# A change to a kernel

A Trainium2 kernel in raw Bass. Each change is traced through the code before it is run; then its result is given, and at the end why.

## The inputs

From the reference program:

~~~python
kernel_name = 'mk_perceiver_d2_seqx_r4_e1a62c'
~~~

The reference program's inputs, by name, type and shape:

~~~text
x: float32 [32, 32, 512]
ctx_512: float32 [32, 257, 128]
L0_xattn_Wq: float32 [2048, 512]
L0_xattn_w_kc_q: float32 [16, 128, 384]
L0_xattn_w_kc_kv: float32 [16, 128, 128]
L0_xattn_W_qr: float32 [16, 384, 64]
L0_xattn_W_kr: float32 [16, 128, 64]
L0_xattn_Wo: float32 [512, 2048]
L0_attn_Wq: float32 [512, 512]
L0_attn_bq: float32 [512]
L0_attn_Wk: float32 [512, 64]
L0_attn_bk: float32 [64]
L0_attn_Wv: float32 [512, 64]
L0_attn_bv: float32 [64]
L0_attn_Wo: float32 [512, 512]
L0_attn_bo: float32 [512]
L0_ffn_SU_ug: float32 [512]
L0_ffn_SU_dp: float32 [2048]
L0_ffn_Wscale_ug: float32 [4096]
L0_ffn_Wscale_dp: float32 [512]
L0_ffn_W_up: float32 [2048, 512]
L0_ffn_W_gate: float32 [2048, 512]
L0_ffn_W_down: float32 [512, 2048]
L1_xattn_Wq: float32 [2048, 512]
L1_xattn_w_kc_q: float32 [16, 128, 384]
L1_xattn_w_kc_kv: float32 [16, 128, 128]
L1_xattn_W_qr: float32 [16, 384, 64]
L1_xattn_W_kr: float32 [16, 128, 64]
L1_xattn_Wo: float32 [512, 2048]
L1_attn_w_qkv: float32 [512, 1536]
L1_attn_w_out: float32 [512, 512]
L1_attn_q_gamma: float32 [32]
L1_attn_k_gamma: float32 [32]
L1_ffn_gate_weight: float32 [32, 512]
L1_ffn_gate_up_proj: float32 [32, 384, 512]
L1_ffn_down_proj: float32 [32, 512, 192]
L1_ffn_layer_alpha: float32 []
~~~

## The kernel

This version passes the check below. Parts that the changes do not touch are left out, as marked.

~~~python
from contextlib import ExitStack
import numpy as np
import concourse.bass as bass
from concourse import mybir
ALU = mybir.AluOpType
ACT = mybir.ActivationFunctionType
F32 = mybir.dt.float32
F32R = mybir.dt.float32r
U32 = mybir.dt.uint32
AX_X = mybir.AxisListType.X
P = 128
BANK = 512
B, S, D = 32, 32, 512
TOK = B * S
NT = TOK // P
BPT = P // S
KD = D // P
L, DC = 257, 128
LC = (L - 1) // P
XH, XK, DCQ, RR = 16, 128, 384, 64
# ... lines 21 to 33 left out
OUT_HEADS = 4
GROUPS = XH // OUT_HEADS
SLOT = 2560
NSLOT = 3
# ... lines 38 to 49 left out
    def wait_ge(self, signal, n):
        value = signal.base + n
        if n > 0 and self.passed.get(id(signal.sem), 0) < value:
            self.e.wait_ge(signal.sem, value)
            self.passed[id(signal.sem)] = value
# ... lines 55 to 66 left out
    return tuple(v[index] for v in pair)
# ... lines 68 to 71 left out
class Shared:
# ... lines 73 to 77 left out
        self.psum = lambda first, n=1: banks[:, first:first + n, :].rearrange("p a n -> p (a n)")
# ... lines 79 to 94 left out
        self.normed = take("normed", 0)
# ... lines 96 to 123 left out
    def normalise(self, dve, g, use):
# ... lines 125 to 127 left out
        dve.e.tensor_scalar(self.xn[use % 3][:], self.x[:, i, :], self.moments[:, i, 0:1], self.rstd[:, i:i + 1],
                            ALU.subtract, ALU.mult).then_inc(self.normed.sem, 1)
    def turn(self, pe, g, use, bank):
        pe.wait_ge(self.ident_landed, 16)
        pe.wait_ge(self.normed, g + 1)
# ... lines 133 to 136 left out
class Weights:
    def __init__(self, sh, k, ap, src, n):
        self.sh, self.k, self.ap, self.src, self.n = sh, k, ap, src, n
    def load(self, sp):
        if self.k >= NSLOT:
            for signal, n in self.sh.w_free[self.k - NSLOT]:
                sp.wait_ge(signal, n)
        sp.e.dma_start(self.ap[:, 0:self.n], self.src[:, 0:self.n]).then_inc(self.sh.w_landed[self.k % NSLOT].sem, 16)
    def landed(self, eng):
        eng.wait_ge(self.sh.w_landed[self.k % NSLOT], 16 * (self.k // NSLOT + 1))
class Stage:
    def __init__(self, sh, number, left):
        self.sh, self.g0, self.left = sh, NT * number, left
# ... lines 150 to 167 left out
    def next_root(self, pool, i):
        self.sh.root(pool, self.g0 + NT + i)
class LatentAttention(Stage):
    def __init__(self, sh, name, number, left, arena):
        super().__init__(sh, number, left)
        self.name, self.arena = name, arena
        self.after = None
        self.q = self.sb("q", [P, self.HELD, 2, GROUPS, BANK], F32R)
        self.far = sh.nc.dram_tensor(f"{name}_far", (P, 2, NT - self.HELD, GROUPS, BANK), F32, kind="Internal").ap()
    def sb(self, n, shape, dt=F32, arena=None):
        return (arena or self.arena).enter_context(self.sh.nc.sbuf_tensor(f"{self.name}_{n}", shape, dt))
    def queries_done(self, eng):
        for signal, n in self.queries:
            eng.wait_ge(signal, n)
    def query_signals(self):
        take = self.take
        self.hi_set, self.lo_set = take("q0_set", 3 * XH), take("q1_set", 3 * XH)
        self.queries = [(self.hi_set, 3 * XH), (self.lo_set, 3 * XH)]
        self.sent_far, self.sent_next = take("expert_landed0", 32 * GROUPS), take("expert_landed1", 16 * GROUPS)
    def attention_memory(self):
# ... lines 188 to 193 stand in the diff
        self.kv = [sb(f"kv{i}", [P, 3, DC]) for i in range(self.NKV)]
        self.kT = [tuple(sb(f"kT_{v}{i}", [P, LC * P], F32R) for v in ("hi", "lo")) for i in range(2)]
# ... lines 196 to 202 stand in the diff
        self.tabs_landed = take("rope_landed", 32)
        self.folded = take("folded", XH)
        self.wn_hi, self.wn_lo = take("wn_set", XH), take("norm_sum", XH)
        self.q_back = [take(f"expert_landed{2 + n}", 16 * GROUPS * len(range(self.HELD + n, NT, 2))) for n in range(2)]
        self.rope = take("rope", 5 * B)
        self.kT_made = take("kT_made", B)
        self.kT_hi, self.kT_lo = take("kT_set", 2 * B), take("squared", B)
        self.scored = take("scored", 2 * B)
        self.peak = take("peak", 3 * B)
        self.exped = take("exped", 5 * B)
        self.weighed = take("weighed", 3 * B)
        self.prob_turned = take("prob_turned", 2 * B)
        self.pT_hi = take("pT_hi", 2 * B)
        self.pT_lo = take("pT_lo", 2 * B)
        self.kv_split = take("kv_split", 2 * B)
        self.mixed = take("mixed", B)
        self.ctx_hi, self.ctx_lo = take("ctx_set", B), take("copied", B)
        self.projected = take("projected", BPT * NT)
        self.x_set = take("x_set", NT)
        self.ends = [(self.x_set, NT)]
# ... lines 223 to 237 stand in the diff
    def out_bank(self, i):
        return self.c_bank if i == NT - 1 else self.o_bank
    def by_head(self, ap, n):
# ... lines 241 to 261 left out
        for (out, a, b), (hi, _, _) in zip(self.query_places(1, h, t), self.query_places(0, h, t)):
# ... lines 263 to 281 left out
        at = b % BPT * P
        return self.q[:, self.slot(b // BPT), v, :, at:at + P]
    def of_head(self, i, v, h):
# ... lines 285 to 292 stand in the diff
            if o >= 0 and o // BPT + self.HELD < NT:
                self.take_back(sp, o)
    def take_back(self, sp, o):
        i, g = o // BPT + self.HELD, o % BPT
        sp.wait_ge(self.sent_far, 32 * GROUPS)
        sp.wait_ge(self.sent_next, 16 * GROUPS)
# ... lines 299 to 301 left out
    def taken_back(self, eng, i):
        n = i - self.HELD
        if n >= 0:
            eng.wait_ge(self.q_back[n % 2], 16 * GROUPS * (n // 2 + 1))
    def first_context(self, sp):
        self.keys_free(sp)
        sp.e.dma_start(self.kcos[:].rearrange("p a n -> p (a n)"), self.sh.d["kcos"]).then_inc(self.tabs_landed.sem, 16)
        sp.e.dma_start(self.ksin[:].rearrange("p a n -> p (a n)"), self.sh.d["ksin"]).then_inc(self.tabs_landed.sem, 16)
        self.load_context(sp, 0)
        self.load_context(sp, 1)
    def load_context(self, sp, b):
        raw, landed, ctx = self.craw[b % 2], self.c_landed[b % 2], self.sh.d["ctx"]
        if b >= 2:
            sp.wait_ge(self.rope, 5 * (b - 2) + 3)
        for c in range(LC):
            sp.e.dma_start(raw[:, c, :], ctx[b, c * P:(c + 1) * P, :]).then_inc(landed.sem, 16)
        sp.e.dma_start(raw[:, LC, :], ctx[b, L - 1:L, :].to_broadcast([P, DC])).then_inc(landed.sem, 16)
    def first_keys(self, pool):
        self.keys_free(pool)
        self.rotate_keys(pool, 0)
        self.rotate_keys(pool, 1)
    def pool_attention(self, pool):
        for b in range(B + self.LAG_VALUES + BPT):
            t = b - self.LAG_TURN
            if 0 <= t < B:
                kv, (hi, lo) = self.kv[t % self.NKV], self.kvs[t % 2]
# ... lines 328 to 330 left out
                pool.e.tensor_tensor(lo[:], kv[:, 0:LC, :], hi[:], ALU.subtract).then_inc(self.kv_split.sem, 1)
            if b + 2 < B:
                self.rotate_keys(pool, b + 2)
# ... lines 334 to 341 stand in the diff
        pool.wait_ge(self.c_landed[b % 2], 48 * (b // 2 + 1))
        pool.wait_ge(self.kv_split, 2 * (b - self.NKV + 1))
        pool.wait_ge(self.kT_made, b - self.NKV + 1)
# ... lines 345 to 347 left out
        pool.e.tensor_tensor(rot[:, :, 0:hw], raw[:, :, hw:DC], self.ksin[:, :, 0:hw], ALU.mult).then_inc(self.rope.sem, 1)
        pool.e.tensor_tensor(rot[:, :, hw:DC], raw[:, :, 0:hw], self.ksin[:, :, hw:DC], ALU.mult).then_inc(self.rope.sem, 1)
        pool.wait_ge(self.rope, 5 * b + 3)
        pool.e.tensor_tensor(dst[:], dst[:], rot[:], ALU.add).then_inc(self.rope.sem, 1)
        pool.wait_ge(self.rope, 5 * b + 4)
# ... lines 353 to 362 stand in the diff
                self.turn_keys(pe, b + 1)
            if b < B:
                self.score(pe, b)
            if 0 <= b - self.LAG_VALUES < B:
                self.mix(pe, b - self.LAG_VALUES)
            if self.FIRST + b < XH:
                self.folds_kept(pe, self.FIRST + b)
                self.fold_out(pe, self.FIRST + b, self.o_bank)
            if 0 <= b - self.LAG_TURN < B:
                self.turn_probs(pe, b - self.LAG_TURN)
            if b >= self.LAG_VALUES + BPT:
                o = b - self.LAG_VALUES - BPT
# ... lines 375 to 377 left out
    def fold_out(self, pe, h, bank):
        weights, at = self.out_w[h // OUT_HEADS], (h % OUT_HEADS) * OUT_PACK
# ... lines 380 to 426 left out
    def project_out(self, pe, i, part):
# ... lines 428 to 431 left out
        self.folds_kept(pe, XH)
        heads = range(OUT_HEADS * part, OUT_HEADS * (part + 1))
        accumulate(pe, self.out_bank(i), [p for h in heads for p in parts(
# ... lines 435 to 441 stand in the diff
        for b in range(B + self.LAG_VALUES + BPT):
            if b + 1 < B:
                self.keep_keys(act, b + 1)
            if b < B:
                self.exponent(act, b)
            if self.FIRST + b < XH:
                self.keep_folded(act, self.FIRST + b, self.o_bank)
            t = b - self.LAG_TURN
            if 0 <= t < B:
# ... lines 451 to 454 left out
            if 0 <= b - self.LAG_VALUES < B:
                self.keep_context(act, b - self.LAG_VALUES)
            o = b - self.LAG_VALUES - BPT + 1
# ... lines 458 to 463 left out
    def keep_folded(self, act, h, bank):
        act.wait_ge(self.folded, h + 1)
        act.e.copy(self.wn[0][:, h, :], bank).then_inc(self.wn_hi.sem, 1)
# ... lines 467 to 473 left out
    def exponent(self, act, b):
        dst, (neg, sums, tail) = self.prob[b % 3], (self.small[b % 4][:, n, :] for n in (1, 2, 3))
        act.wait_ge(self.peak, 3 * b + 3)
        if b == 0:
            act.wait_ge(self.sent_next, 16 * GROUPS)
        if b == 1:
            act.wait_ge(self.sent_far, 32 * GROUPS)
# ... lines 481 to 486 left out
    def vector_attention(self, dve):
        self.queries_done(dve)
        for h in range(self.FIRST):
            self.folded_lo(dve, h, self.fold_bank_of(h))
# ... lines 491 to 498 stand in the diff
                self.find_peak(dve, b)
            if 0 <= b - 1 < B:
                self.weigh(dve, b - 1)
            if 0 <= t < B:
                for c in range(LC):
# ... lines 504 to 509 stand in the diff
                self.after.halves_lo(dve, o - self.LAST)
            if o >= 0 and o % BPT == BPT - 1:
# ... lines 512 to 517 left out
    def folded_lo(self, dve, h, bank):
        hi, lo = cut(self.wn, slice(None), h)
        dve.wait_ge(self.wn_hi, h + 1)
        dve.e.tensor_tensor(lo, bank, hi, ALU.subtract).then_inc(self.wn_lo.sem, 1)
    def keys_lo(self, dve, b):
        hi, lo = self.kT[b % 2]
        dve.wait_ge(self.kT_hi, 2 * b + 2)
        dve.e.tensor_tensor(lo[:], self.k_bank[:, 0:LC * P], hi[:], ALU.subtract).then_inc(self.kT_lo.sem, 1)
    def context_lo(self, dve, b):
        dve.wait_ge(self.ctx_hi, b + 1)
        dve.e.scalar_tensor_tensor(out=self.of_batch(b, 1), in0=self.c_bank.rearrange("p (g n) -> p g n", g=GROUPS),
                                   scalar=self.last_key[:, b % self.NLAST:b % self.NLAST + 1], in1=self.of_batch(b, 0),
                                   op0=ALU.add, op1=ALU.subtract).then_inc(self.ctx_lo.sem, 1)
# ... lines 531 to 549 left out
class FoldedQueries(LatentAttention):
    PAIRS = XH // 2
    AHEAD, ASKED = NT // 2, NT // 2 + 2
    def __init__(self, sh, name, number, left, arena):
        super().__init__(sh, name, number, left, arena)
        self.cols, self.width = columns(L0_PACK)
        n = self.PAIRS
# ... lines 557 to 563 stand in the diff
            self.kr = [tuple(sb(f"kr_{v}{i}", [P, 2 * DC], F32R) for v in ("hi", "lo")) for i in range(2)]
            self.qr = [tuple(sb(f"qr_{v}{i}", [P, BANK], F32R) for v in ("hi", "lo")) for i in range(2)]
        self.h_hi, self.h_lo = take("h_hi", NT), take("h_lo", NT)
        self.folded1, self.folded3, self.t1_set = take("fold1", n), take("fold3", n), take("t1_set", n)
        self.mq_hi, self.mq_lo = take("mq_hi", n), take("mq_lo", n)
        self.kr_hi, self.kr_lo = take("kr_hi", n), take("kr_lo", n)
        self.asked, self.widened = take("asked", 2 * n), take("wide_again", 2 * n)
        self.qr_hi, self.qr_lo = take("qr_hi", 2 * n), take("qr_lo", 2 * n)
# ... lines 572 to 588 left out
    def load_first(self, sp):
        x = self.sh.x
        for i in range(NT):
# ... lines 592 to 594 left out
            if i == self.AHEAD - 1:
                self.head_w[0].load(sp)
    def sync(self, sp):
        self.load_first(sp)
        for g in range(1, self.PAIRS):
            if g == NSLOT:
                self.first_context(sp)
            if g == 6:
                self.send(sp, 0)
            self.head_w[g].load(sp)
# ... lines 605 to 618 stand in the diff
        self.begin(eng)
    def tensor(self, pe):
        self.begin(pe)
        n = self.PAIRS
# ... lines 623 to 652 left out
    def fold_1(self, pe, g):
        bank = self.fold_bank(0)
        self.head_w[g].landed(pe)
        pe.wait_ge(self.t1_set, g)
# ... lines 657 to 661 left out
    def fold_3(self, pe, g):
        bank, wq = self.fold_bank(1), self.w(g, "wq")
        pe.wait_ge(self.t1_set, g + 1)
        pe.wait_ge(self.mq_hi, g)
        pe.wait_ge(self.mq_lo, g)
# ... lines 667 to 672 left out
    def ask(self, pe, g, t):
        pe.wait_ge(self.mq_hi, g + 1)
        pe.wait_ge(self.mq_lo, g + 1)
        pe.wait_ge(self.h_hi, (t + 1) * NT // 2)
        pe.wait_ge(self.h_lo, (t + 1) * NT // 2)
        pe.wait_ge(self.qr_hi, 2 * (g - 1) + t + 1)
        pe.wait_ge(self.qr_lo, 2 * (g - 1) + t + 1)
        accumulate(pe, self.ask_bank(t), [p for k in range(KD) for p in parts(
            cut(self.mq[g % 2], slice(None), slice(k * P, (k + 1) * P)), self.tokens(k, t))]).then_inc(self.asked.sem, 1)
    def widen(self, pe, g, t):
# ... lines 683 to 685 left out
        pe.wait_ge(self.qr_hi, n + 1)
        pe.wait_ge(self.qr_lo, n + 1)
# ... lines 688 to 728 left out
    def keep_fold(self, act, g):
        act.wait_ge(self.folded1, g + 1)
        act.wait_ge(self.folded3, g - 1)
        act.e.copy(self.t1[g % 2][:], self.fold_bank(0)[:, 0:2 * RR]).then_inc(self.t1_set.sem, 1)
    def mq_high(self, act, g):
        act.wait_ge(self.folded3, g + 1)
        act.wait_ge(self.asked, 2 * (g - 1))
        act.e.copy(self.mq[g % 2][0][:], self.fold_bank(1)).then_inc(self.mq_hi.sem, 1)
# ... lines 737 to 739 left out
    def qr_high(self, act, g, t):
        act.wait_ge(self.asked, 2 * g + t + 1)
        act.wait_ge(self.widened, 2 * (g - 1) + t + 1)
        act.e.copy(self.qr[t][0][:], self.ask_bank(t)).then_inc(self.qr_hi.sem, 1)
# ... lines 744 to 781 left out
    def rows_lo(self, dve, i):
        dve.wait_ge(self.h_hi, i + 1)
        dve.e.tensor_tensor(self.hT[1][:, :, i * P:(i + 1) * P], self.rows_bank(i).rearrange("p (k n) -> p k n", k=KD),
                            self.hT[0][:, :, i * P:(i + 1) * P], ALU.subtract).then_inc(self.h_lo.sem, 1)
    def mq_low(self, dve, g):
        hi, lo = self.mq[g % 2]
        dve.wait_ge(self.mq_hi, g + 1)
        dve.e.tensor_tensor(lo[:], self.fold_bank(1), hi[:], ALU.subtract).then_inc(self.mq_lo.sem, 1)
    def qr_low(self, dve, g, t):
        hi, lo = self.qr[t]
        dve.wait_ge(self.qr_hi, 2 * g + t + 1)
        dve.e.tensor_tensor(lo[:], self.ask_bank(t), hi[:], ALU.subtract).then_inc(self.qr_lo.sem, 1)
# ... lines 794 to 797 left out
    def gpsimd(self, pool):
# ... lines 799 to 801 left out
        for g in range(self.PAIRS):
            hi, lo = self.kr[g % 2]
            pool.wait_ge(self.kr_hi, g + 1)
            pool.e.tensor_tensor(lo[:], self.w(g, "kr").rearrange("p e n -> p (e n)"), hi[:], ALU.subtract).then_inc(self.kr_lo.sem, 1)
# ... lines 806 to 808 left out
class RotatedQueries(LatentAttention):
    def __init__(self, sh, name, number, left, arena, left_early):
# ... lines 811 to 813 left out
        self.units = [(h, t) for h in range(XH) for t in range(2)]
# ... lines 815 to 818 left out
            self.qh = [tuple(sb(f"qh_{v}{i}", [P, BANK], F32R) for v in ("hi", "lo")) for i in range(2)]
            self.turn_part = [sb(f"turn_part{i}", [P, 2, BANK]) for i in range(2)]
            self.y = [sb(f"y{i}", [P, QC, BANK]) for i in range(3)]
            self.ws = [tuple(sb(f"ws_{v}{i}", [P, KD * XK + DCQ], F32R) for v in ("hi", "lo")) for i in range(2)]
            self.cosq, self.sinq = sb("cosq", [P, QC, P]), sb("sinq", [P, QC, P])
            self.hT = tuple(sb(f"hT_{v}", [P, KD, TOK], F32R) for v in ("hi", "lo"))
# ... lines 825 to 828 left out
        self.u_made, self.u_set = take("u_made", XH), take("u_set", XH)
        self.asked, self.qh_hi, self.qh_lo = take("asked", n), take("qh_hi", n), take("qh_lo", n)
        self.pair_wide, self.rest_wide = take("pair_wide", n), take("rest_wide", n)
        self.swapped = take("swapped", 2 * n)
        self.sin_set, self.cos_set = take("sin_set", 2 * n), take("cos_set", 2 * n)
# ... lines 834 to 836 left out
        self.head_w = [sh.add_weights(sh.d[f"{name}_heads"][h], self.width,
                                      [(self.u_made, h + 1), (self.ws_hi, h + 1), (self.wq_lo, h + 1),
                                       (self.kcq_lo, h + 1)]) for h in range(XH)]
        self.swap = [sh.add_rows([(self.rest_set, k + 1)]) for k in range(n)]
        self.attention_memory()
    ASK, SMALL = 3, 7
# ... lines 843 to 847 left out
    def tokens(self, k, t):
        return cut(self.hT, slice(None), k, slice(t * BANK, (t + 1) * BANK))
    def sync(self, sp):
        for h in range(XH):
# ... lines 852 to 867 stand in the diff
    def begin_early(self, eng):
        for signal, n in self.left_early:
            eng.wait_ge(signal, n)
# ... lines 871 to 900 left out
    def ask(self, pe, k):
# ... lines 902 to 906 left out
        if k >= 3 and k % 2:
            pe.wait_ge(self.u_set, (k - 3) // 2 + 1)
        pe.wait_ge(self.ws_hi, h + 1)
        pe.wait_ge(self.wq_lo, h + 1)
        accumulate(pe, self.sh.psum(self.ASK), [p for c in range(KD) for p in parts(
            cut(self.ws[h % 2], slice(None), slice(c * XK, (c + 1) * XK)), self.tokens(c, t))]).then_inc(self.asked.sem, 1)
    def fold_u(self, pe, h):
        bank, asked = self.sh.psum(self.ASK), min(2 * h + 3, len(self.units))
        self.head_w[h].landed(pe)
        pe.wait_ge(self.qh_hi, asked)
        pe.wait_ge(self.qh_lo, asked)
# ... lines 918 to 921 left out
    def widen(self, pe, k):
        h, t = self.units[k]
        if k >= 2:
            pe.wait_ge(self.sin_set, 2 * (k - 1))
            pe.wait_ge(self.cos_set, 2 * (k - 1))
            pe.wait_ge(self.swapped, 2 * (k - 1))
# ... lines 928 to 937 left out
    def narrow(self, pe, k):
        h, t = self.units[k]
        pe.wait_ge(self.u_set, h + 1)
# ... lines 941 to 946 left out
    def scalar(self, act):
# ... lines 948 to 952 left out
        for i in range(NT):
            self.turned(act, i)
            act.e.copy(self.hT[0][:, :, i * P:(i + 1) * P],
# ... lines 956 to 960 left out
        n = len(self.units)
        for k in range(n):
# ... lines 963 to 965 left out
            act.e.copy(buf[0:hw, :], self.wide(k, 2)[hw:P, :]).then_inc(self.swapped.sem, 1)
            act.e.copy(buf[hw:P, :], self.wide(k, 2)[0:hw, :]).then_inc(self.swapped.sem, 1)
            if k % 2 and k // 2 + 2 < XH:
# ... lines 969 to 978 stand in the diff
        h, t = self.units[k]
        act.wait_ge(self.narrowed, k + 1)
        self.keep_query_hi(act, h, t, self.sh.psum(self.SMALL))
    def keep_u(self, act, h):
        act.wait_ge(self.u_made, h + 1)
        act.wait_ge(self.narrowed, 2 * (h - 1))
        act.e.copy(self.u[h % 2][:].rearrange("p c n -> p (c n)"),
                   self.sh.psum(self.ASK)[:, 0:QC * P]).then_inc(self.u_set.sem, 1)
# ... lines 987 to 990 left out
    def query_hi(self, act, k):
        act.wait_ge(self.asked, k + 1)
# ... lines 993 to 1017 left out
    def rows_lo(self, dve, i):
        dve.wait_ge(self.h_hi, i + 1)
        dve.e.tensor_tensor(self.hT[1][:, :, i * P:(i + 1) * P], self.sh.psum(i).rearrange("p (k n) -> p k n", k=KD),
                            self.hT[0][:, :, i * P:(i + 1) * P], ALU.subtract).then_inc(self.h_lo.sem, 1)
# ... lines 1022 to 1025 left out
    def turn_sines(self, dve, k):
# ... lines 1027 to 1029 left out
        for c in range(2):
            dve.e.tensor_tensor(self.by_tile(self.turn_part[k % 2][:, 1 - c, :], 1), self.by_tile(self.wide(k, c), 1),
                                self.table(self.sinq[:, c:c + 1], 1), ALU.mult).then_inc(self.sin_set.sem, 1)
    def turn_cosines(self, dve, k):
        dve.wait_ge(self.narrowed, k - 2)
        for c, m in ((0, 2), (2, 1)):
            if c == 2:
                dve.wait_ge(self.rest_wide, k + 1)
                dve.wait_ge(self.swapped, 2 * k + 2)
            out = self.y[k % 3][:, c:c + m].rearrange("p c n -> p (c n)")
            dve.e.tensor_tensor(self.by_tile(out, m), self.by_tile(self.wide(k, c, m), m),
                                self.table(self.cosq[:, c:c + m], m), ALU.mult).then_inc(self.cos_set.sem, 1)
    def query_lo(self, dve, k):
        hi, lo = self.qh[k % 2]
        dve.wait_ge(self.qh_hi, k + 1)
        dve.e.tensor_tensor(lo[:], self.sh.psum(self.ASK), hi[:], ALU.subtract).then_inc(self.qh_lo.sem, 1)
# ... lines 1046 to 1050 left out
    def gpsimd(self, pool):
        self.begin(pool)
        for k in range(len(self.units)):
            buf, y = self.sh.xn[self.swap[k] % 3], self.y[k % 3]
            pool.wait_ge(self.tabs, 32)
            pool.wait_ge(self.swapped, 2 * k + 2)
            pool.e.tensor_tensor(self.by_tile(buf[:], 1), self.by_tile(buf[:], 1), self.table(self.sinq[:, 2:3], 1),
                                 ALU.mult).then_inc(self.rest_sin.sem, 1)
            pool.wait_ge(self.sin_set, 2 * k + 2)
            pool.wait_ge(self.cos_set, 2 * k + 1)
# ... lines 1061 to 1063 left out
            pool.wait_ge(self.cos_set, 2 * k + 2)
# ... lines 1065 to 1074 left out
class SelfAttention(Stage):
    def __init__(self, sh, name, number, left, arena, groups, normed, left_early):
        super().__init__(sh, number, left)
        self.name, self.groups, self.normed, self.left_early = name, groups, normed, left_early
        self.tpg, self.kw, self.vw = AT // groups, groups * P, groups * P if normed else groups * DH
        kw, vw, take = self.kw, self.vw, self.take
        def sb(n, shape, dt=F32):
            return arena.enter_context(sh.nc.sbuf_tensor(f"{name}_{n}", shape, dt))
        def row_buffers(n):
            return [tuple(sb(f"hT_{v}{i}", [P, KD, P], F32R) for v in ("hi", "lo")) for i in n]
        def pair(key, shape):
            return [sb(f"{key}{w}", [P, *shape]) for w in range(2)]
        def halves(key, n):
            return tuple(sb(f"{key}_{v}", [P, KD, n], F32R) for v in ("hi", "lo"))
        self.w_q = halves("wq", D)
        if normed:
            self.sq, self.part_c, self.part_s = pair("sq", (D,)), pair("part_c", (AH, DH)), pair("part_s", (AH, DH))
            third, q_rows, late = row_buffers(range(2, 3)), [], []
# ... lines 1093 to 1100 stand in the diff
            self.gam = sb("gam", [P, 4, DH])
        else:
            self.bias = {key: sb(key, [P, n]) for key, n in (("bq", D), ("bk", kw), ("bv", vw), ("bo", D))}
        self.clear_early = [sb("kbd0", [P, groups, BPT, P])]
        kbd1, self.vbd = sb("kbd1", [P, groups, BPT, P]), [sb(f"vbd{i}", [P, BPT, groups, P]) for i in range(3)]
# ... lines 1106 to 1112 stand in the diff
        self.qTb, self.pr = late[0:2], late[2:4]
        self.pTb = [sb(f"pTb{i}", [P, AT, P]) for i in range(2)]
# ... lines 1115 to 1120 stand in the diff
        self.cleared = take("cleared", 5)
        self.w_hi = take("w_hi", 3)
        self.w_lo, self.wk_lo = take("w_lo", 2), take("wk_lo", 1)
        self.tabs_set = take("tabs_set", 2 if normed else 0)
        self.qkv_made = take("qkv_made", 3 * NT)
        if normed:
# ... lines 1127 to 1130 left out
            self.cos_set = take("qk_set", 2 * NT)
# ... lines 1132 to 1151 left out
        self.after = None
# ... lines 1153 to 1249 left out
    def halves_pool(self, pool):
# ... lines 1251 to 1254 left out
        pool.e.tensor_tensor(self.w_k[1][:], self.w[1].ap[:, 0:KD * self.kw].rearrange("p (k n) -> p k n", k=KD),
                             self.w_k[0][:], ALU.subtract).then_inc(self.wk_lo.sem, 1)
# ... lines 1257 to 1321 left out
    def project(self, pe, i):
        pe.wait_ge(self.h_hi, i + 1)
        pe.wait_ge(self.h_lo, i + 1)
        for which, (w_, n) in enumerate(((self.w_q, D), (self.w_k, self.kw), (self.w_v, self.vw))):
# ... lines 1326 to 1330 left out
            if i:
# ... lines 1332 to 1335 left out
                else:
                    pe.wait_ge(self.cos_set, 2 * (i - 1) + which + 1)
# ... lines 1338 to 1341 left out
        for which, what, n, turned in ((0, "q", AT, self.q_turned), (1, "k", self.groups, self.k_turned)):
# ... lines 1343 to 1409 left out
    def input_hi(self, act, i):
        self.turned(act, i)
        act.wait_ge(self.qkv_made, 3 * (i - 2))
        act.e.copy(self.hT[i % 3][0][:], self.sh.psum(7).rearrange("p (k n) -> p k n", k=KD)).then_inc(self.h_hi.sem, 1)
# ... lines 1414 to 1506 left out
    def input_lo(self, dve, i):
        hi, lo = self.hT[i % 3]
# ... lines 1509 to 1513 left out
        for which, (key, n) in enumerate((("bq", D), ("bk", self.kw), ("bv", self.vw))):
# ... lines 1515 to 1533 left out
    def turn_cosines(self, dve, i):
        for w in range(2):
# ... lines 1536 to 1539 left out
            dve.e.tensor_tensor(self.part_c[w][:], self.heads(self.sh.psum(w)), self.across(self.cosg[:, w, :]),
                                ALU.mult).then_inc(self.cos_set.sem, 1)
    def turn_and_norm(self, dve, i):
        for w in range(2):
            root = self.tiny[:, i, 2 + w, :].rearrange("p (h o) -> p h o", o=1).to_broadcast([P, AH, DH])
            dve.wait_ge(self.cos_set, 2 * i + w + 1)
# ... lines 1546 to 1583 left out
    def gpsimd(self, pool):
        self.begin(pool)
        for i in range(NT + 5):
            if i < NT and self.normed:
                hd = DH // 2
                for w in range(2):
# ... lines 1590 to 1594 left out
                    for lo, hi in ((0, hd), (hd, 0)):
                        pool.e.tensor_tensor(self.part_s[w][:, :, lo:lo + hd], q[:, :, hi:hi + hd],
                                             self.across(self.sing[:, w, lo:lo + hd]), ALU.mult).then_inc(self.turned_pool.sem, 1)
# ... lines 1598 to 1617 left out
class HadamardFfn(Stage):
# ... lines 1619 to 1621 left out
        self.after = None
        take = self.take
        def sb(n, shape, dt=F32):
            return arena.enter_context(sh.nc.sbuf_tensor(f"{name}_{n}", shape, dt))
# ... lines 1626 to 1633 left out
        self.ug = [tuple(sb(f"ug_{v}{i}", [P, KD * P], F32R) for v in ("hi", "lo")) for i in range(3)]
        self.sg = [sb(f"sg{i}", [P, TOK]) for i in range(2)]
        self.hT = tuple(sb(f"hT_{v}", [P, KD, TOK], F32R) for v in ("hi", "lo"))
# ... lines 1637 to 1735 left out
    def widen_and_down(self, pe):
        for n in range(2 * FC):
# ... lines 1738 to 1749 left out
            for t in range(2):
                self.hx_ready(pe, t)
                accumulate(pe, unit[:, t * BANK:(t + 1) * BANK], [p for k in range(KD) for p in parts(
                    cut(self.ug[n % 3], slice(None), slice(k * P, (k + 1) * P)),
                    cut(self.hT, slice(None), k, slice(t * BANK, (t + 1) * BANK)))]).then_inc(self.ug_made.sem, 1)
# ... lines 1755 to 1790 left out
    def rows_hi(self, act, i):
        act.wait_ge(self.h_summed, 4 * i + 4)
        act.e.copy(self.hT[0][:, :, i * P:(i + 1) * P], self.sums[i % 2]).then_inc(self.hx_hi.sem, 1)
# ... lines 1794 to 1800 left out
    def vector(self, dve):
# ... lines 1802 to 1812 left out
        done = 0
        for a in range(FC):
            done = self.sum_down(dve, done, False, self.down_dve)
# ... lines 1816 to 1865 left out
    def gpsimd(self, pool):
        self.begin(pool)
        self.split_up_lo(pool, 0)
        done = 0
        for a in range(FC):
# ... lines 1871 to 1873 left out
            done = self.sum_down(pool, done, True, self.down_pool)
# ... lines 1875 to 1877 left out
    def split_up_lo(self, pool, n):
        hi, lo = self.ug[n % 3]
        pool.wait_ge(self.ug_hi, n + 1)
        pool.e.tensor_tensor(lo[:], self.ug_source(n), hi[:], ALU.subtract).then_inc(self.ug_lo.sem, 1)
class Experts(Stage):
# ... lines 1883 to 1886 left out
    GU = KD * 2 * EI
    WCOLS = GU + 2 * D
    NW, NX, NY, AHEAD = 6, 6, 3, 5
    LAID, NLIM = NE + 4, 3
    NW_EARLY = 2
    def __init__(self, sh, name, number, left, arena, out, left_early):
# ... lines 1893 to 1895 left out
        def sb(n, shape, dt=F32):
            return arena.enter_context(sh.nc.sbuf_tensor(f"{name}_{n}", shape, dt))
        self.rows_of = sh.nc.dram_tensor("moe_rows", (TOK + P, self.WIDE), F32, kind="Internal").ap()
        self.counts = sh.nc.dram_tensor("moe_counts", (NE, TOK), F32, kind="Internal").ap()
        self.sums = [sh.nc.dram_tensor(f"moe_sums{t}", (TOK + P, D), F32, kind="Internal").ap() for t in range(2)]
        self.h = sb("h", [P, NT, D])
        self.hT = [sb(f"hT{i}", [P, D]) for i in range(2)]
        self.tri, self.tri_r = sb("tri", [P, TOK]), sb("tri_r", [P, TOK], F32R)
        self.member = sb("member", [P, NT, P], F32R)
        self.upto = sb("upto", [P, TOK], F32R)
        self.gate, self.alpha = sb("gate", [P, KD, NE]), sb("alpha", [P, 1])
        self.iota, self.lane = sb("iota", [P, NE]), sb("lane", [P, 1])
        self.places, self.count_to = sb("places", [P, self.COLS]), sb("count_to", [P, self.COLS])
        self.steps, self.before = sb("steps", [P, TOPK]), sb("before", [P, P])
        self.number, self.slots = sb("number", [P, 1]), sb("slots", [P, 1])
        self.combine, self.pb = sb("combine", [P, NT, NE]), sb("pb", [P, NT, NE])
        self.rest, self.part, self.only = (sb(n, [P, NT, NE]) for n in ("rest", "part", "only"))
        self.top, self.atf, self.scaled, self.fb = (sb(n, [P, NT, TOPK]) for n in ("top", "atf", "scaled", "fb"))
        self.same = sb("same", [P, NT, TOPK + 1])
        self.at = sb("at", [P, NT, TOPK], U32)
        self.one = sb("one", [P, 8, NT])
        self.held, self.full = sb("held", [P, 1]), sb("full", [P, TOPK])
        self.blocks, self.first, self.last = sb("blocks", [P, 1]), sb("first", [P, 1]), sb("last", [P, 1])
        self.begun = sb("begun", [P, self.COLS])
        self.owner, self.owner_r = sb("owner", [P, self.COLS]), sb("owner_r", [P, self.COLS], F32R)
        self.limit, self.who = sb("limit", [P, self.COLS]), sb("who", [P, self.COLS])
        self.more = sb("more", [1, self.COLS])
        self.fresh_i, self.next_i, self.slot_i, self.who_i = (
            sb(n, [1, self.COLS], U32) for n in ("fresh_i", "next_i", "slot_i", "who_i"))
        self.w = sb("w", [P, self.NW, self.WCOLS])
        self.sign = sb("sign", [P, TOK])
        self.found, self.row_f = sb("found", [P, n]), sb("row_f", [P, n])
        self.spare = sb("spare", [P, n])
        self.row = sb("row", [P, n], U32)
        self.is_who, self.picked = sb("is_who", [P, NE]), sb("picked", [P, NE])
# ... lines 1931 to 1936 left out
        self.laid = [sb(f"laid{i}", [P, TOK]) for i in range(self.NLIM)]
# ... lines 1938 to 1981 left out
    def sync(self, sp):
# ... lines 1983 to 1993 left out
        for i in range(NT):
            sp.wait_ge(x_done, i + 1)
            sp.e.dma_start(self.sums[0][i * P:(i + 1) * P, :], self.sh.x[:, i, :]).then_inc(self.x_kept.sem, 16)
            if i == 0:
                sp.e.dma_start(self.sums[0][TOK:TOK + P, :], self.sh.x[:, 0, :]).then_inc(self.x_kept.sem, 16)
# ... lines 1999 to 2004 left out
        for g, (a, b) in enumerate(self.GROUPS):
# ... lines 2006 to 2008 left out
            if g == 0:
                sp.e.dma_start(self.rows_of[TOK:TOK + P, D:D + NE], self.combine[:, 0, :]).then_inc(self.shares_kept.sem, 16)
# ... lines 2011 to 2013 left out
        for j in range(1, self.BLOCKS - self.NW + 1):
# ... lines 2015 to 2020 left out
            sp.e.dma_start(self.w[:, bass.ds(slot, 1), :].rearrange("p o n -> p (o n)"),
                           d["experts"][bass.ds(e, 1), :, :].rearrange("o p n -> (o p) n"),
                           bounds_check="skip_entire_dma", cond=fresh).then_inc(self.w_in[(j + self.NW - 1) % self.NW].sem, 16)
# ... lines 2024 to 2032 left out
    def lay_counts(self, sp, j):
# ... lines 2034 to 2039 left out
        sp.e.dma_start(self.laid[n % self.NLIM][:], self.counts[bass.ds(e, 1), :].to_broadcast([P, TOK])).then_inc(
            self.laid_in[n % self.NLIM].sem, 16)
    def keep_normed(self, sp, i):
        sp.wait_ge(self.sh.normed, self.g0 + i + 1)
        sp.e.dma_start(self.rows_of[i * P:(i + 1) * P, 0:D], self.h[:, i, :]).then_inc(self.h_kept.sem, 16)
        if i == 0:
            sp.e.dma_start(self.rows_of[TOK:TOK + P, 0:D], self.h[:, 0, :]).then_inc(self.h_kept.sem, 16)
    def load(self, sp, e):
        sp.e.dma_start(self.w[:, e, :], self.sh.d["experts"][e, :, :]).then_inc(self.w_in[e].sem, 16)
# ... lines 2049 to 2052 left out
    GROUPS = ((0, 4), (4, NT))
# ... lines 2054 to 2121 left out
    def turn_tile(self, pe, i):
        self.begin_early(pe)
        pe.wait_ge(self.sh.normed, self.g0 + i + 1)
# ... lines 2125 to 2128 left out
    def ask(self, pe, i):
# ... lines 2130 to 2132 left out
        accumulate(pe, out, [(self.hT[i % 2][:, k * P:(k + 1) * P], self.gate[:, k, :]) for k in range(KD)]).then_inc(self.logits.sem, 1)
# ... lines 2134 to 2174 left out
    def hidden(self, pe, j, slot):
        pe.wait_ge(self.w_in[j % self.NW], 16 * (j // self.NW + 1))
# ... lines 2177 to 2193 left out
    def scalar(self, act):
        sh = self.sh
# ... lines 2196 to 2199 left out
        act.e.copy(self.upto[:, 0:BANK], sh.psum(3)).then_inc(self.upto_set.sem, 1)
        act.wait_ge(self.counted, 2)
        act.wait_ge(self.plan, 1)
        act.e.copy(self.upto[:, BANK:TOK], sh.psum(4)).then_inc(self.upto_set.sem, 1)
# ... lines 2204 to 2207 left out
        act.e.copy(self.tri[0:NE, :], self.upto[0:NE, :]).then_inc(self.counts_set.sem, 1)
# ... lines 2209 to 2229 left out
    def keep_tile(self, act, i):
        self.turned(act, i)
        act.wait_ge(self.logits, i - 1)
        act.e.copy(self.hT[i % 2][:], self.sh.psum(i % 2)).then_inc(self.hT_set.sem, 1)
# ... lines 2234 to 2253 left out
    def vector(self, dve):
        sh = self.sh
# ... lines 2256 to 2280 left out
        hi, lo = self.last_parts()
        dve.wait_ge(self.last_hi, 1)
        dve.e.tensor_tensor(lo, self.y_bank(self.LAST), hi, ALU.subtract).then_inc(self.last_lo.sem, 1)
# ... lines 2284 to 2300 left out
    def find_row(self, dve, j):
        found, half, spare = self.found[:, j:j + 1], self.row_f[:, j:j + 1], self.spare[:, j:j + 1]
        dve.wait_ge(self.seen, j + 1)
        dve.e.tensor_scalar(half, found, float(TOK), 0.5, ALU.add, ALU.mult).then_inc(self.row_set.sem, 1)
        dve.e.tensor_scalar(spare, found, float(TOK) - 1.0, self.lane[:, 0:1], ALU.is_ge, ALU.mult).then_inc(self.row_set.sem, 1)
# ... lines 2306 to 2317 left out
    def norm_rows(self, dve, i):
        dve.wait_ge(self.sh.rstd_set, self.g0 + i + 1)
        dve.e.tensor_scalar(self.h[:, i, :], self.sh.x[:, i, :], self.sh.moments[:, i, 0:1], self.sh.rstd[:, i:i + 1],
                            ALU.subtract, ALU.mult).then_inc(self.sh.normed.sem, 1)
    def make_plan(self, dve):
# ... lines 2323 to 2345 left out
        e.tensor_scalar(self.more[:], self.who[0:1, :], NE - self.NW + 0.5, None, ALU.is_lt).then_inc(self.planned.sem, 1)
# ... lines 2347 to 2394 left out
        pb, rest, part, only, combine = (t[:, a:b, :] for t in (self.pb, self.rest, self.part, self.only, self.combine))
# ... lines 2396 to 2436 left out
        sh = Shared(nc, ctx, d)
# ... lines 2438 to 2444 left out
        first.after = stage(SelfAttention, "L0a", KVH, False, first.mixed_all)
        first.after.after = stage(HadamardFfn, "L0f", first.after.projected_all, first.after.turned_all)
        second = first.after.after.after = stage(RotatedQueries, "L1x", first.after.after.widened)
        second.after = stage(SelfAttention, "L1a", AT, True, second.mixed_all)
        second.after.after = stage(Experts, "L1f", out, second.after.projected_all)
# ... lines 2450 to 2610 left out
~~~

## The check

Each version is built for the chip and then run in the instruction-level simulator with its race detector on. The run must end, and the outputs must be finite and agree with the reference within bounds. A version can fail by a data race, a semaphore race, a deadlock, NaN or inf, wrong values, a read of memory that it has not written, or a refusal by the build. The simulator fills memory that was never written with NaN and refuses most reads of bytes that still belong to an earlier tile.

## Change 1, to the kernel above

~~~diff
--- before.py
+++ after.py
@@ -188,6 +188,7 @@
         sb, take, sh = self.sb, self.take, self.sh
         self.pT = tuple(sb(f"pT_{v}", [P, LC, BANK], F32R) for v in ("hi", "lo"))
         self.prob = [sb(f"prob{i}", [P, 4, LC * P]) for i in (2, 1, 0)][::-1]
+        self.wn = tuple(sb(f"wn_{v}", [P, XH, D], F32R) for v in ("hi", "lo"))
         self.craw = [sb(f"craw{i}", [P, 3, DC]) for i in range(2)]
         self.rot = sb("rot", [P, 3, DC])
         self.kcos, self.ksin = sb("kcos", [P, 3, DC]), sb("ksin", [P, 3, DC])
@@ -196,7 +197,6 @@
         self.last_key = sb("last_key", [P, self.NLAST])
         self.kvs = [tuple(sb(f"kvs_{v}{i}", [P, LC, DC], F32R) for v in ("hi", "lo")) for i in range(2)]
         self.small = [sb(f"small4_{i}", [P, 5, 4]) for i in range(4)]
-        self.wn = tuple(sb(f"wn_{v}", [P, XH, D], F32R) for v in ("hi", "lo"))
         self.s_bank = [sh.psum(i) for i in range(3)]
         self.o_bank, self.t_bank, self.c_bank, self.k_bank = sh.psum(3), sh.psum(4, 2), sh.psum(6), sh.psum(7)
         self.c_landed = [take(f"c_landed{i}", 48 * B // 2) for i in range(2)]
@@ -223,15 +223,14 @@
         self.mixed_all = [(self.x_set, NT - 1), (self.ctx_hi, B), (self.ctx_lo, B), (self.kT_hi, 2 * B), (self.kT_lo, B)]
         self.out_w = [sh.add_weights(sh.d[f"{self.name}_out"][n], OUT_HEADS * OUT_PACK, [(self.folded, OUT_HEADS * (n + 1))])
                       for n in range(XH // OUT_HEADS)]
-    LAG_TURN, LAG_VALUES = 2, 3
+    LAG_TURN, LAG_VALUES, LAG_ROOT = 2, 3, 2
     HALF = NT // 2
     HELD = 3
     NKV, NLAST = 4, 8
-    KEYS = (5 + NKV) * 3 * DC
     FIRST = XH - (LAG_VALUES + BPT)
     LAST = (NT - 1) * BPT
     def fold_bank_of(self, h):
-        return self.sh.psum((3, 6, 4, 5)[h % 4])
+        return self.sh.psum((6, 4, 5, 3)[h % 4])
     def folds_kept(self, eng, n):
         eng.wait_ge(self.wn_hi, n)
         eng.wait_ge(self.wn_lo, n)
@@ -285,8 +284,8 @@
         return self.q[:, self.slot(i), v, h // OUT_HEADS, h % OUT_HEADS:BANK:OUT_HEADS]
     def keys_free(self, eng):
         self.queries_done(eng)
-    def sync_attention(self, sp):
-        for b in range(B + 1):
+    def sync_attention(self, sp, loaded):
+        for b in range(loaded - 2, B + 1):
             if b + 2 < B:
                 self.load_context(sp, b + 2)
             o = b - self.LAG_VALUES - BPT - 1
@@ -334,8 +333,10 @@
             o = b - self.LAG_VALUES - BPT
             if o == self.LAST:
                 self.after.halves_pool(pool)
-            if o >= 0 and o % BPT == BPT - 1:
-                self.next_root(pool, o // BPT)
+            done = o - self.LAG_ROOT
+            if done >= 0 and done % BPT == BPT - 1:
+                self.next_root(pool, done // BPT)
+        self.next_root(pool, NT - 1)
     def rotate_keys(self, pool, b):
         raw, dst, rot, hw = self.craw[b % 2], self.kv[b % self.NKV], self.rot, DC // 2
         pool.wait_ge(self.tabs_landed, 32)
@@ -353,10 +354,11 @@
         pool.e.tensor_tensor(dst[:, 0:LC, :], dst[:, 0:LC, :], dst[:, LC:LC + 1, :].to_broadcast([P, LC, DC]),
                              ALU.subtract).then_inc(self.rope.sem, 1)
     def tensor_attention(self, pe):
-        self.queries_done(pe)
         for h in range(self.FIRST):
+            self.fold_ready(pe, h)
             self.folds_kept(pe, h - 3)
             self.fold_out(pe, h, self.fold_bank_of(h))
+        self.queries_done(pe)
         self.turn_keys(pe, 0)
         for b in range(B + self.LAG_VALUES + BPT):
             if b + 1 < B:
@@ -435,7 +437,6 @@
             tuple(self.of_head(i, v, h) for v in range(2)), cut(self.wn, slice(None), h))],
             first=part == 0, last=part == BPT - 1).then_inc(self.projected.sem, 1)
     def scalar_attention(self, act):
-        self.queries_done(act)
         for h in range(self.FIRST):
             self.keep_folded(act, h, self.fold_bank_of(h))
         self.keep_keys(act, 0)
@@ -491,8 +492,6 @@
         self.keys_lo(dve, 0)
         for b in range(B + self.LAG_VALUES + BPT):
             o, t = b - self.LAG_VALUES - BPT, b - self.LAG_TURN
-            if 0 <= b - self.LAG_VALUES - 1 < B:
-                self.context_lo(dve, b - self.LAG_VALUES - 1)
             if b + 1 < B:
                 self.keys_lo(dve, b + 1)
             if b < B:
@@ -504,6 +503,8 @@
                     hi, lo = cut(self.pT, slice(None), c)
                     dve.wait_ge(self.pT_hi, 2 * t + c + 1)
                     dve.e.tensor_tensor(lo, self.t_bank[:, c * BANK:(c + 1) * BANK], hi, ALU.subtract).then_inc(self.pT_lo.sem, 1)
+            if 0 <= b - self.LAG_VALUES < B:
+                self.context_lo(dve, b - self.LAG_VALUES)
             if self.FIRST + b < XH:
                 self.folded_lo(dve, self.FIRST + b, self.o_bank)
             if o >= self.LAST:
@@ -557,7 +558,6 @@
         with ExitStack() as part:
             sb, take = (lambda n, shape, dt=F32: self.sb(n, shape, dt, part)), self.take
             self.away_far, self.away_next = sb("away_far", [P, 2, self.HALF, BANK], F32R), sb("away_next", [P, 2, BANK], F32R)
-            sb("room", [P, self.KEYS])
             self.hT = tuple(sb(f"hT_{v}", [P, KD, TOK], F32R) for v in ("hi", "lo"))
             self.t1 = [sb(f"t1_{i}", [P, 2 * RR]) for i in range(2)]
             self.mq = [tuple(sb(f"mq_{v}{i}", [P, KD * P], F32R) for v in ("hi", "lo")) for i in range(2)]
@@ -605,14 +605,28 @@
         self.send(sp, 1)
         self.out_w[0].load(sp)
         self.send(sp, 2)
-        for n in range(1, len(self.out_w)):
+        for n in range(1, NSLOT):
             self.out_w[n].load(sp)
-            if n == NSLOT - 1:
-                self.send(sp, 3)
-        self.sync_attention(sp)
+        self.load_context(sp, 2)
+        self.load_context(sp, 3)
+        self.send(sp, GROUPS - 1)
+        self.out_w[NSLOT].load(sp)
+        self.sync_attention(sp, 4)
     def send(self, sp, q):
         self.send_next(sp, q, self.pair_sets(2 * q + 1, 0))
         self.send_far(sp, q, self.pair_sets(2 * q + 1, 1))
+    def fold_ready(self, pe, h):
+        n = self.PAIRS
+        if h == 0:
+            pe.wait_ge(self.qr_hi, 2 * n - 1)
+            pe.wait_ge(self.qr_lo, 2 * n - 1)
+        elif h == 1:
+            pe.wait_ge(self.t1_set, n)
+        elif h == 2:
+            pe.wait_ge(self.mq_hi, n)
+            pe.wait_ge(self.mq_lo, n)
+        elif h == 3:
+            self.queries_done(pe)
     def pair_sets(self, g, t):
         return 6 * g + (4, 6)[t]
     def keys_free(self, eng):
@@ -852,16 +866,28 @@
             if h >= 7 and h % OUT_HEADS == OUT_HEADS - 1:
                 self.send(sp, h // OUT_HEADS - 1)
             self.head_w[h].load(sp)
+        self.first_context(sp)
         for n in range(NSLOT):
             self.out_w[n].load(sp)
+        self.load_context(sp, 2)
+        self.load_context(sp, 3)
         self.send(sp, GROUPS - 1)
-        self.first_context(sp)
         self.out_w[NSLOT].load(sp)
-        self.sync_attention(sp)
+        self.sync_attention(sp, 4)
     def send(self, sp, q):
         h = OUT_HEADS * q + OUT_HEADS - 1
         self.send_next(sp, q, self.query_sets(h, 0))
         self.send_far(sp, q, self.query_sets(h, 1))
+    def keys_free(self, eng):
+        eng.wait_ge(self.asked, len(self.units))
+    def fold_ready(self, pe, h):
+        n = len(self.units)
+        if h == 0:
+            pe.wait_ge(self.sin_set, 2 * n)
+            pe.wait_ge(self.cos_set, 2 * n)
+            pe.wait_ge(self.swapped, 2 * n)
+        elif h == 3:
+            pe.wait_ge(self.u_set, XH)
     def kept_units(self, eng, n):
         if n > 0:
             self.query_kept(eng, self.query_sets(*self.units[n - 1]))
@@ -969,10 +995,10 @@
                 self.split_weights_hi(act, k // 2 + 2)
             if k + 2 < n:
                 self.query_hi(act, k + 2)
+            if k % 2 == 0:
+                self.keep_u(act, k // 2)
             if k >= 1:
                 self.keep_query(act, k - 1)
-            if k % 2 == 0:
-                self.keep_u(act, k // 2)
         self.keep_query(act, n - 1)
         self.scalar_attention(act)
     def keep_query(self, act, k):
@@ -1093,8 +1119,9 @@
         else:
             third, late = row_buffers(range(2, 3)), [*pair("qTb", (AT, P)), *pair("pr", (AH, S))]
             q_rows = pair("qn", (D,))
-        self.hT = row_buffers(range(2)) + third
-        self.w_k, self.w_v = halves("wk", kw), halves("wv", vw)
+        self.hT, self.w_k = row_buffers(range(2)) + third, halves("wk", kw)
+        if not normed:
+            self.w_v = halves("wv", vw)
         self.mask = sb("mask", [P, S])
         if normed:
             self.cosg, self.sing = sb("cosg", [P, 2, DH]), sb("sing", [P, 2, DH])
@@ -1106,7 +1133,7 @@
         self.kbd = [self.clear_early[0], kbd1]
         self.clear_late = [self.vbd[0], kbd1, *self.vbd[1:]]
         if not normed:
-            self.clear_early, self.clear_late = [*self.clear_early, kbd1, *self.vbd[0:2]], [self.vbd[2]]
+            self.clear_early, self.clear_late = [*self.clear_early, kbd1, self.vbd[0]], self.vbd[1:]
         q_rows += [sb(f"qn{i}", [P, D]) for i in range(len(q_rows), 3)]
         self.qkv = [q_rows, *([sb(f"{key}{i}", [P, n]) for i in range(3)] for key, n in (("kn", kw), ("vn", vw)))]
         late = late or [*pair("qTb", (AT, P)), *pair("pr", (AH, S))]
@@ -1115,6 +1142,8 @@
         self.oTb = [sb(f"oTb{i}", [P, AT, P]) for i in range(2)]
         self.on = sb("on", [P, D])
         self.tiny = sb("tiny", [P, NT, 8, AH])
+        if normed:
+            self.w_v = halves("wv", vw)
         self.n_tabs = 9 if normed else 5
         self.h_hi, self.h_lo = take("h_hi", NT), take("h_lo", NT)
         self.tabs = take("attn_tabs", 16 * self.n_tabs)
~~~

### Trace

1. The hunks in order.
- `wn` (2 x 16 x 512 x 4 = 65536 B) moves ahead of `craw`.
- `LAG_ROOT = 2` is added, `KEYS` is removed, and `fold_bank_of` becomes (6, 4, 5, 3).
- `sync_attention(sp, loaded)` starts at `loaded - 2`.
- The pool delays `next_root`.
- PE calls `fold_ready` per fold and waits `queries_done` after the folds; act loses `queries_done`.
- DVE runs `context_lo` one trip earlier.
- `room` is removed.
- Both `sync` methods preload contexts 2 and 3.
- Rotated gains `keys_free` and `fold_ready`.
- `keep_u` goes before `keep_query`.
- In SelfAttention, normed `w_v` moves to the end, and plain `vbd1` becomes a late clear.

2. Folded memory. `away_far` is 2x4x512x4 = 16384 B and `away_next` 4096 B, 20480 together. `pT` 8192 plus `prob` 12288 is also 20480, so `wn` starts exactly at `hT`. `hT` is 32768 B, which equals `wn[0]`. Then t1 1024, mq 8192, kr 4096 and qr 8192 lie under `wn[1]`. The query part ends at 20480 + 54272 = 74752. `craw` starts at 86016, beyond it, so dropping `room` leaves the early keys clear.

3. Does act overwrite `hT` too soon without `queries_done`? `keep_folded` waits `folded >= h + 1`. PE has issued every ask before fold 0, and the Trainium skill page on TensorE states that matmuls start and complete in program order. `wn[1]` is written by DVE, which still begins `vector_attention` with `queries_done`. Closed.

4. Folded banks. Fold 0 uses bank 6 after qr 15 (n = 8), the count of unit (7, 0). Fold 1 uses bank 4 after t1 8. Fold 2 uses bank 5 after mq 8. Fold 3 uses bank 3 after all queries. The bodies of `ask_bank` and `fold_bank` are left out, but the waits fit banks 6, 4 and 5. Fold 4 returns to bank 6 with `folds_kept(1)`, so fold 0 has been read. Fold 8 uses bank 6, and fold 9 on `o_bank` waits for 9 kept, which also covers `c_bank` 6 at b = 3 and the turns at b = 2.

5. Rotated banks. ASK is 3 and SMALL is 7; the last unit's wide banks match 4 to 6. Fold 0 waits `sin_set`, `cos_set` and `swapped` at 64, which are all the printed reads of the wide banks. Fold 3 waits `u_set` 16, the last read of ASK. `turn_keys(0)` on bank 7 follows `queries_done`. Closed.

6. Rotated memory. After the away pair: u about 3072, qh 8192, turn_part 8192, y 18432, ws 14336, tables 3072, which puts `hT` near 55296 to 88064. `wn` ends at 65536, so the nine 1536 B key buffers end at 79360, inside `hT`. `keys_free` waits `asked` 32, the last `hT` reads. Act writes `wn[0]` only after `keep_query(31)` has waited `narrowed` 32. The exact u declaration is left out.

7. Can SP stall? `first_context` waits `asked` 32, and `send(2)` precedes it at h = 15. `load_context(2)` waits rope 3 and `load_context(3)` rope 8, from `rotate_keys(0)` and `(1)`, which need only contexts 0 and 1 and the tables. `send(3)` is needed first by `exponent`. `out_w[3]` waits fold 4, fed by `out_w[0]`. `sync_attention(sp, 4)` starts at b = 2 and loads context 4 first; o stays negative for the skipped trips. No cycle.

8. `keep_u` at k = 2: `query_hi(4)` has just been issued, `fold_u(1)` needs qh 5, and `u[1]` needs `narrowed` 0. At k = 30: `min(33, 32)` = 32 and `narrowed` 28. It does not need `keep_query(k - 1)`. Narrow k-1 needs only unit k-2 kept, on the previous trip. Closed.

9. `context_lo(b - 3)` in trip b waits `ctx_hi`, which act makes in that trip after its pT copies. DVE has by then made both pT lows of b-2, and mix b-3 needs lows from trip b-1. The last is batch 31 at b = 34, within 39 trips. `folds_kept` for the next trip is unaffected.

10. Roots: o reaches 31, so `done` reaches 29, giving tiles 0 to 6 at 3, 7, ..., 27 and tile 7 after the loop. That is eight in order. A DVE or act wait on a root inside the loop would sit in lines left out; a one-tile lag would still be met.

11. Early SelfAttention writes. q takes 49152 B, so `wn` now lies at 69632 to 135168. Plain, with two groups: `vbd0` ends near 68992 and `vbd1` near 73088, which crosses `wn`; it is now cleared late. Normed: `w_k` ends at 57344, the old `w_v` would reach 73728 and cross `wn`, and `kbd0` now ends near 66688. The new `w_v` begins near 140416, over tables, kv, kT and kvs, whose reads end before `ctx_hi` and `ctx_lo` at 32, both in `mixed_all`. Closed, given base addresses as they appear.

12. What follows normed attention? `Experts` gets `second.after.projected_all` as its early signal and keeps `NW_EARLY = 2`. Its `h` to `upto` take 36864 B, the small tables some 4 to 6 KB, then `w`. Two slots could reach past 57344, where mask, tables and `kbd0` have moved in place of `w_v`. If `projected_all` means only qkv projection, a load could meet a late read of these. Its definition, EI and the early load's waits are left out, so the overlap stays possible and unproven.

13. Forecast. The counts, banks and address fits close throughout. The riskiest new access that closes is act's early `wn[0]` write, held by `act.wait_ge(self.folded, h + 1)`. The residual risk is a data race of the early expert weights with the shifted `kbd0`. On the printed lines, a pass is somewhat more likely.

Verdict before the run: it passes the check (chance of passing: 62 in 100).

### Result

The version failed with a data race.

~~~text
RaceCondition: Single-core race (core 0)
WRITE(L1f_w) without proper synchronization with prior op READ(L1a_mask) which is DVE instruction #1637, but this WRITE is only synchronized with DVE instructions through #1629. The current op is SDMA packets on HWDGE queue of SP (qSPDynamicHW) engines 0,1,2,3,4,5,6,7,8,9,10,11,12,13,14,15 (#352 on engine 0).
Prior Instruction I-26722 : DVE TensorTensor wait:S[s_p_turned]>=12 out=[dt.float32@L1a_pr1_set:[[512, 128], [1, 512]]] in=[dt.float32@banks_set+3072:[[4096, 128], [1, 512]], dt.float32@L1a_mask_set:[[32, 128], [0, 16], [1, 32]]] op=AluOpType.add  update:S[s_masked]++1
Current Instruction I-682 :  SP DMACopy out=[dt.float32@L1f_w_set:[[15360, 128], [1, 2560]]] in=[dt.float32@in_experts_set:[[2560, 128], [1, 2560]]] queue=qSPDynamicHW mode=Copy oob_is_err=True cce_op=AluOpType.bypass single_packet=False ant_dge_precooked=True  update:S[s_expert_landed0]+=16
~~~

## Trying a fix

Step 12 found it: the `L1f_w` write raising `expert_landed0` is slot 0's early load, over `L1a_mask`, read by DVE #1637 while the write is ordered only through #1629. Slot 1 faces the shifted `kbd0`, so both loads should wait for the full leave.

~~~diff
--- before.py
+++ after.py
@@ -1918,5 +1918,5 @@
     NW, NX, NY, AHEAD = 6, 6, 3, 5
     LAID, NLIM = NE + 4, 3
-    NW_EARLY = 2
+    NW_EARLY = 0
     def __init__(self, sh, name, number, left, arena, out, left_early):
         super().__init__(sh, number, left)
~~~

With no early slot, all six expert loads likely follow the stage's full wait, which covers the mask, tables and `kbd0`; the new memory layout stays. The smaller early tensors lie below 57344, where nothing moved. The use of `NW_EARLY` is left out, so a zero count might drop a load or meet a bad index. A second race elsewhere in the changed layout may also have been hidden. A pass is more likely than not. Chance of passing: 72 in 100.

The patched version passed the check.

The pass shows that the race is gone with `NW_EARLY = 0`; it was not run on a chip. The patch cures the fault by order, and gives up the overlap of both slots' loads with attention, while the change's own lines stay. That slot 1 needed it, and that all six loads now follow the full wait, are guesses at left-out lines, and the run tested neither alone. Placement is another cure: in `SelfAttention`, keep buffers already dead under the early slots.

## Why change 1 failed

An early load on SP may cover only bytes whose last read and last write by the compute engines are ordered before it, by the early signal or by another wait that the load passes. The rule comes from the code, where `Experts` receives `second.after.projected_all` for its early work, and from the message. Before the change the normed `w_v`, 16384 B from 57344 to 73728, lay there. Its readers are likely the projections, so it likely protected the passing kernel.

A chip would be exposed too (not run). Nothing orders the DMA with the DVE read, so expert weights could be added as mask.

The trace in hindsight. Step 12 reached the place and named the mask, then left it as "possible and unproven", and step 13 forecast a pass. Step 12's own figures, with 10240 B a slot (`WCOLS` with the 192 of the printed input shapes), decide that two slots overlap: 36864 + 4096 + 20480 = 61440, already above 57344, so the overlap in addresses was not open; only the order was.

The table estimate "some 4 to 6 KB" was also too low. For slot 0 to touch a mask at 57344, `w` must start above 47104, which takes more than 10240 B of tables.

The remaining question was whether the early signal covers mask reads. The name `projected_all`, set against the separate `left` list and the mask's likely use on scores after projection, pointed to no.

Step 11 closed the move by testing only the stage before, through `mixed_all`, and not the stage after. Step 13 said that the address fits "close throughout", which the open overlap of step 12 already contradicted.

To carry over. When a buffer is moved out of an arena that the next stage reuses early, add up the next stage's early-written range and check that the early signal, or another wait before the write, follows the last read and the last write of every buffer that slid into it.
